# First full version of a fused cross-attention and LoRA feed-forward kernel: hand-synchronised engines, split fp16 matmuls, three phases sharing SBUF

A Trainium2 kernel in raw Bass, reviewed for correctness before it was run.

## The reference

~~~python
import numpy as np
import jax
import jax.numpy as jnp
def _softmax(x, axis=-1):
    return jax.nn.softmax(x, axis=axis)
def _gelu(x):
    return jax.nn.gelu(x, approximate=True)
def _silu(x):
    return jax.nn.silu(x)
def _sigmoid(x):
    return jax.nn.sigmoid(x)
def _layernorm(x, axis=-1, eps=1e-05):
    m = jnp.mean(x, axis=axis, keepdims=True)
    v = jnp.var(x, axis=axis, keepdims=True)
    return (x - m) / jnp.sqrt(v + eps)
def _scatter_add(tgt, idx, src, axis=0):
    return tgt.at[idx].add(src)
def _segment_sum(src, seg, n):
    return jax.ops.segment_sum(src, seg, n)
kernel_name = 'mk_xattn_ffn_d1_seqx_r2_356b4e'
def setup_inputs(seed: int=0):
    np.random.seed(seed)
    _w = jnp.asarray
    def _rec_inputs():
        import jax
        import jax.numpy as jnp
        _rk = jax.random.key(seed)
        x = -0.0003929 + 0.9999 * jax.random.normal(jax.random.fold_in(_rk, 1), (16, 256, 2048), jnp.float32)
        _lenS = 256 - jax.random.randint(jax.random.fold_in(_rk, 7), (16,), 0, max(1, 256 // 4) + 1, jnp.int32)
        _lenS2 = 256 - jax.random.randint(jax.random.fold_in(_rk, 8), (16,), 0, max(1, 256 // 4) + 1, jnp.int32)
        _ctx_1024P = jax.random.normal(jax.random.fold_in(_rk, 11), (16, 16, 512), jnp.float32)
        _ctx_1024c = jax.random.dirichlet(jax.random.fold_in(_rk, 511), 0.3 * jnp.ones((16,), jnp.float32), (16, 256))
        _ctx_1024t = jnp.einsum('bsk,bkd->bsd', _ctx_1024c, _ctx_1024P)
        _ctx_1024t = _ctx_1024t * jax.lax.rsqrt(jnp.mean(jnp.square(_ctx_1024t)) + 1e-12) * 0.953939
        ctx_1024 = -1.39393e-06 + 0.999914 * (_ctx_1024t + 0.3 * jax.random.normal(jax.random.fold_in(_rk, 611), (16, 256, 512), jnp.float32))
        return (x, ctx_1024)
    x, ctx_1024 = _rec_inputs()
    def _L0_xattn_setup():
        import jax, jax.numpy as jnp
        import numpy as np
        import math
        DIM_V = 256
        key = jax.random.key(seed)
        k1, k2, k3, k4, k5, k6 = jax.random.split(key, 6)
        B, C, N, M = (8, DIM_V, 2048, 512)
        pcd_up = jax.random.normal(k1, (B, C, N), dtype=jnp.float32)
        pcd_down = jax.random.normal(k2, (B, C, M), dtype=jnp.float32)
        s = 1.0 / math.sqrt(C)
        Wq = jax.random.normal(k3, (C, C), dtype=jnp.float32) * s
        Wk = jax.random.normal(k4, (C, C), dtype=jnp.float32) * s
        Wv = jax.random.normal(k5, (C, C), dtype=jnp.float32) * s
        Wskip = jax.random.normal(k6, (C, C), dtype=jnp.float32) * s
        return {'pcd_up': pcd_up, 'pcd_down': pcd_down, 'Wq': Wq, 'Wk': Wk, 'Wv': Wv, 'Wskip': Wskip}
    _L0_xattn_all = _L0_xattn_setup()
    _L0_xattn_in = {k: v for k, v in _L0_xattn_all.items() if k in ('Wq', 'Wk', 'Wv', 'Wskip')}
    del _L0_xattn_all
    def _L0_ffn_setup():
        import jax, jax.numpy as jnp
        import numpy as np
        B_, S, D_IN, D_OUT = (4, 1024, 2048, 2048)
        N, RANK, ALPHA = (8, 16, 32)
        SCALE = ALPHA / RANK
        key = jax.random.key(seed)
        kx, ka, kb, kw, kbias = jax.random.split(key, 5)
        x = jax.random.normal(kx, (B_, S, D_IN), dtype=jnp.float32)
        lora_A = jax.random.normal(ka, (N, RANK, D_IN), dtype=jnp.float32) * (1.0 / np.sqrt(D_IN))
        lora_B = jax.random.normal(kb, (N, D_OUT, RANK), dtype=jnp.float32) * (1.0 / np.sqrt(RANK))
        W = jax.random.normal(kw, (D_OUT, D_IN), dtype=jnp.float32) * (1.0 / np.sqrt(D_IN))
        bias = jax.random.normal(kbias, (D_OUT,), dtype=jnp.float32) * 0.01
        lora_weights = jnp.full((N,), 1.0 / N, dtype=jnp.float32)
        return {'x': x, 'lora_A': lora_A, 'lora_B': lora_B, 'W': W, 'bias': bias, 'lora_weights': lora_weights}
    _L0_ffn_all = _L0_ffn_setup()
    _L0_ffn_in = {k: v for k, v in _L0_ffn_all.items() if k in ('lora_A', 'lora_B', 'W', 'bias', 'lora_weights')}
    del _L0_ffn_all
    return {'x': x, 'ctx_1024': ctx_1024, 'L0_xattn_Wq': _L0_xattn_in['Wq'], 'L0_xattn_Wk': _L0_xattn_in['Wk'], 'L0_xattn_Wv': _L0_xattn_in['Wv'], 'L0_xattn_Wskip': _L0_xattn_in['Wskip'], 'L0_ffn_lora_A': _L0_ffn_in['lora_A'], 'L0_ffn_lora_B': _L0_ffn_in['lora_B'], 'L0_ffn_W': _L0_ffn_in['W'], 'L0_ffn_bias': _L0_ffn_in['bias'], 'L0_ffn_lora_weights': _L0_ffn_in['lora_weights']}
def reference(x, ctx_1024, L0_xattn_Wq, L0_xattn_Wk, L0_xattn_Wv, L0_xattn_Wskip, L0_ffn_lora_A, L0_ffn_lora_B, L0_ffn_W, L0_ffn_bias, L0_ffn_lora_weights):
    import jax
    import jax.numpy as jnp
    def _L0_xattn_ref(pcd_up, pcd_down, Wq, Wk, Wv, Wskip):
        import jax, jax.numpy as jnp
        import numpy as np
        import math
        DIM_V = 256
        q = jnp.einsum('oc,bcn->bon', Wq, pcd_up)
        k = jnp.einsum('oc,bcm->bom', Wk, pcd_down)
        v = jnp.einsum('oc,bcm->bom', Wv, pcd_down)
        C = q.shape[1]
        scale = jnp.sqrt(jnp.asarray(C, dtype=q.dtype))
        energy = jnp.einsum('bcn,bcm->bnm', q, k) / scale
        attention = jax.nn.softmax(energy, axis=-1)
        x = jnp.einsum('bnm,bcm->bcn', attention, v)
        skip = jnp.einsum('oc,bcn->bon', Wskip, pcd_up)
        return skip + x
    def _L0_ffn_ref(x, lora_A, lora_B, W, bias, lora_weights):
        import jax, jax.numpy as jnp
        import numpy as np
        B_, S, D_IN, D_OUT = (4, 1024, 2048, 2048)
        N, RANK, ALPHA = (8, 16, 32)
        SCALE = ALPHA / RANK
        h = jnp.einsum('bsd,nrd->nbsr', x, lora_A)
        coef = (SCALE * lora_weights)[:, None, None]
        lora_out = jnp.einsum('nbsr,nor->bso', h, lora_B * coef)
        base = jnp.einsum('bsd,od->bso', x, W) + bias
        return base + lora_out
    x = x + _L0_xattn_ref(_layernorm(x, axis=-1), ctx_1024, L0_xattn_Wq, L0_xattn_Wk, L0_xattn_Wv, L0_xattn_Wskip)
    x = x + _L0_ffn_ref(_layernorm(x, axis=-1), L0_ffn_lora_A, L0_ffn_lora_B, L0_ffn_W, L0_ffn_bias, L0_ffn_lora_weights)
    return x
_drawn_inputs = setup_inputs
def setup_inputs(seed=0):
    import zlib
    import numpy as np
    out = dict(_drawn_inputs(seed))
    spreads = {'L0_ffn_lora_weights': (0.125, 0.2)}
    factors = {'L0_ffn_bias': 8.0}
    for name, (base, spread) in spreads.items():
        noise = np.random.default_rng([zlib.crc32(name.encode()), seed]).standard_normal(out[name].shape)
        drawn = base * np.exp(spread * noise) if base else spread * noise
        out[name] = jnp.asarray(drawn.astype(out[name].dtype))
    for name, factor in factors.items():
        out[name] = (out[name] * factor).astype(out[name].dtype)
    return out
~~~

## The kernel

A first version; none has passed the check yet.

The kernel computes layernorm, cross-attention with a skip path, a second layernorm and a LoRA-augmented linear layer in one launch, with x1 kept in DRAM between the halves. Large products run as three fp16 passes over high and low halves, scaled by exact powers of two, to get near-fp32 accuracy at fp16 cost. Wq and Wk fold into one matrix, and the LoRA update folds into W before the feed-forward. All five engines are software-pipelined with explicit semaphores, and the attention buffers borrow the tail of the still-empty weight tensor.

~~~python
from collections import namedtuple
from contextlib import ExitStack
import concourse.bass as bass
from concourse import mybir
P = 128
NC = 512
EPS = 1e-5
LORA_SCALE = 2.0
XS = 2.0 ** 10
PS = 2.0 ** 14
TOP = 2.0 ** 14
TINY = 2.0 ** -100
ALU = mybir.AluOpType
ACT = mybir.ActivationFunctionType
AX_X = mybir.AxisListType.X
F16 = mybir.dt.float16
F32 = mybir.dt.float32
U32 = mybir.dt.uint32
ABSMAX = bass.bass_isa.ReduceOp.absmax
EXPONENT = 0x7F800000
Step = namedtuple("Step", "g b h p j")
def xattn_ffn(nc, x, ctx_, wq, wk, wvT, wskipT, lora_a, lora_bT, lora_w, wT, bias, x1, out):
    B, C, N = x.shape
    M = ctx_.shape[2]
    R = lora_a.shape[0]
    CT, MT, KT, OC = C // P, M // P, N // P, N // NC
    STEPS = N // NC
    NT = NC // P
    ROWS = B * C // P
    assert CT == 2 and M == NC and R == P and STEPS == 4 and B % 2 == 0 and ROWS % 2 == 0
    def step(b, h, p, j):
        return Step(STEPS * b + j, b, h, p, j)
    def after(s, n=1):
        for _ in range(n):
            if s.j < STEPS - 1:
                s = Step(s.g + 1, s.b, s.h, s.p, s.j + 1)
            else:
                s = Step(s.g + 1, s.b + 1, s.h + s.p, 1 - s.p, 0)
        return s
    def batches(eng, body):
        with eng.Fori(0, B // 2 - 1) as i:
            for p in range(2):
                for j in range(STEPS):
                    body(step(2 * i + p, i, p, j), 2)
        for p in range(2):
            for j in range(STEPS):
                body(step(B - 2 + p, B // 2 - 1, p, j), 1 - p)
    with ExitStack() as stack:
        def sb(name, shape, dt, where=None):
            return (where or stack).enter_context(nc.sbuf_tensor(name, shape, dt))
        def sem(name):
            return stack.enter_context(nc.semaphore(name))
        bank = [stack.enter_context(nc.psum_tensor(f"bank{i}", [P, NC], F32)) for i in range(8)]
        W = sb("W", [P, KT, 2, N], F16)
        def spare(k0, k1):
            return W[:, k0:k1].rearrange("p k s n -> p (k s n)").bitcast(F32)
        xbuf = [spare(KT - 4 + 2 * p, KT - 2 + 2 * p).rearrange("p (t n) -> p t n", t=CT) for p in range(2)]
        raw = spare(KT - 5, KT - 4).rearrange("p (v n) -> p v n", v=2)
        ident = sb("ident", [P, P], F32)
        lora_b_sb = sb("lora_b_sb", [P, N], F32)
        coef = sb("coef", [P, 1], F32)
        carrier = sb("carrier", [P, 1], F32)
        wmax = sb("wmax", [P, KT], F32)
        with ExitStack() as a:
            qk_w = sb("qk_w", [P, 2, CT, C], F32, a)
            mT = sb("mT", [P, CT, C], F32, a)
            wv_sb = sb("wv_sb", [P, CT, C], F32, a)
            wsk_raw = sb("wsk_raw", [P, CT, C], F32, a)
            wsk = sb("wsk", [P, 2, CT, C], F16, a)
            ctx_sb = sb("ctx_sb", [P, CT, M], F32, a)
            xn32 = sb("xn32", [P, CT, NC], F32, a)
            xn = sb("xn", [P, 2, 2, CT, NC], F16, a)
            kk = sb("kk", [P, 2, 2, CT, M], F16, a)
            vT = sb("vT", [P, 2, 2, MT, C], F16, a)
            prob = sb("prob", [P, NT, M], F32, a)
            pT = sb("pT", [P, 2, MT, NC], F16, a)
            skip32 = sb("skip32", [P, CT, NC], F32, a)
            stats = sb("stats", [P, CT, STEPS, 6], F32, a)
            mv = sb("mv", [P, 2, CT, 2], F32, a)
            veps = sb("veps", [P, CT], F32, a)
            half = sb("half", [P, CT], F32, a)
            rstd = sb("rstd", [P, 2, CT], F32, a)
            amax = sb("amax", [P, 2], F32, a)
            gmax = sb("gmax", [P, 2], F32, a)
            cmax = sb("cmax", [P, 2], F32, a)
            pow2 = sb("pow2", [P, 2], F32, a)
            unscale = sb("unscale", [P, 2], F32, a)
            kvscale = sb("kvscale", [P, 2], F32, a)
            escale = sb("escale", [P, 2], F32, a)
            vscale = sb("vscale", [P, 2], F32, a)
            wsk_sc = sb("wsk_sc", [P, 8], F32, a)
            rowmax = sb("rowmax", [P, NT], F32, a)
            nmax = sb("nmax", [P, NT], F32, a)
            rsum = sb("rsum", [P, NT], F32, a)
            rinv = sb("rinv", [P, NT], F32, a)
            KV_STEPS = 6
            ebank, sbank, abank = bank[0:4], bank[4:6], bank[6:8]
            w_in = sem("w_in")
            wv_in = sem("wv_in")
            lora_in = sem("lora_in")
            x_in = [[sem(f"x_in{p}{j}") for j in range(STEPS)] for p in range(2)]
            ctx_in = sem("ctx_in")
            x1_out = sem("x1_out")
            ident_zero, ident_ok = sem("ident_zero"), sem("ident_ok")
            half_ok, lora_b_ok = sem("half_ok"), sem("lora_b_ok")
            mT_done, mT_ok = sem("mT_done"), sem("mT_ok")
            wsk_max, wsk_all, wsk_step = sem("wsk_max"), sem("wsk_all"), sem("wsk_step")
            wsk_hi, wsk_lo = sem("wsk_hi"), sem("wsk_lo")
            bn_done, mv_done, veps_done = sem("bn_done"), sem("mv_done"), sem("veps_done")
            rstd_done = sem("rstd_done")
            kk_done, v_done = sem("kk_done"), sem("v_done")
            kk_raw, v_raw = sem("kk_raw"), sem("v_raw")
            kv_max, kv_all, kv_step = sem("kv_max"), sem("kv_all"), sem("kv_step")
            kv_hi, kv_lo = sem("kv_hi"), sem("kv_lo")
            xn_done, xn_hi, xn_lo = sem("xn_done"), sem("xn_hi"), sem("xn_lo")
            skip_done, skip_out, x1a = sem("skip_done"), sem("skip_out"), sem("x1a")
            att_done, x1b = sem("att_done"), sem("x1b")
            e_done, max_done, nmax_done = sem("e_done"), sem("max_done"), sem("nmax_done")
            exp_done, rinv_done, prob_done = sem("exp_done"), sem("rinv_done"), sem("prob_done")
            t_done, pT_hi, pT_lo = sem("t_done"), sem("pT_hi"), sem("pT_lo")
            x_v = x.rearrange("b (t p) n -> b p t n", p=P)
            x1_v = x1.rearrange("b (t p) n -> b p t n", p=P)
            ctx_v = ctx_.rearrange("b (t p) m -> b p t m", p=P)
            block = a.enter_context(nc.Block())
            @block.sync
            def _(sp):
                for b in range(2):
                    for j in range(STEPS):
                        cols = slice(j * NC, (j + 1) * NC)
                        sp.dma_start(xbuf[b][:, :, cols], x_v[b][:, :, cols]).then_inc(x_in[b][j], 16)
                sp.wait_ge(v_done, 1)
                sp.dma_start(ctx_sb[:], ctx_v[1]).then_inc(ctx_in, 16)
                def body(s, ahead):
                    cols = slice(s.j * NC, (s.j + 1) * NC)
                    sp.wait_ge(x1b, CT * (s.g + 1))
                    sp.dma_start(x1_v[s.b][:, :, cols], xbuf[s.p][:, :, cols]).then_inc(x1_out, 16)
                    sp.wait_ge(x1_out, 16 * (s.g + 1))
                    if ahead == 2:
                        sp.dma_start(xbuf[s.p][:, :, cols], x_v[s.b + 2][:, :, cols]).then_inc(x_in[s.p][s.j], 16)
                        if s.j == 0:
                            sp.wait_ge(v_done, s.b + 2)
                            sp.dma_start(ctx_sb[:], ctx_v[s.b + 2]).then_inc(ctx_in, 16)
                batches(sp, body)
            @block.scalar
            def _(act):
                act.dma_start(ctx_sb[:], ctx_v[0]).then_inc(ctx_in, 16)
                act.dma_start(qk_w[:, 0], wq.rearrange("(t p) c -> p t c", p=P)).then_inc(w_in, 16)
                act.dma_start(qk_w[:, 1], wk.rearrange("(t p) c -> p t c", p=P)).then_inc(w_in, 16)
                act.dma_start(wv_sb[:], wvT.rearrange("(t p) c -> p t c", p=P)).then_inc(wv_in, 16)
                act.dma_start(wsk_raw[:], wskipT.rearrange("(t p) c -> p t c", p=P)).then_inc(wv_in, 16)
                act.dma_start(lora_b_sb[:], lora_bT).then_inc(lora_in, 16)
                act.dma_start(coef[:], lora_w).then_inc(lora_in, 16)
                act.wait_ge(mT_done, CT)
                for t in range(CT):
                    last = act.activation(mT[:, t, :], sbank[t][:, 0:C], ACT.Copy)
                last.then_inc(mT_ok, 1)
                def keys_values_raw(b):
                    act.wait_ge(kk_done, b + 1)
                    for t in range(CT):
                        last = act.activation(raw[:, 0, t * M:(t + 1) * M], sbank[t][:, :], ACT.Copy)
                    last.then_inc(kk_raw, 1)
                    act.wait_ge(v_done, b + 1)
                    for t in range(2):
                        last = act.activation(raw[:, 1, t * NC:(t + 1) * NC], abank[t][:, :], ACT.Copy)
                    last.then_inc(v_raw, 1)
                def keys_values_hi(b, p):
                    act.wait_ge(kv_step, KV_STEPS * b + 4)
                    for v, dst in enumerate((kk, vT)):
                        act.activation(dst[:, p, 0].rearrange("p t n -> p (t n)"), raw[:, v, :], ACT.Copy,
                                       scale=kvscale[:, v:v + 1]).then_inc(kv_hi, 1)
                def exponentials(s):
                    for t in range(NT):
                        act.wait_ge(nmax_done, NT * s.g + t + 1)
                        act.activation(prob[:, t, :], ebank[t][:, :], ACT.Exp, bias=nmax[:, t:t + 1],
                                       scale=escale[:, s.p:s.p + 1], accum_out=rsum[:, t:t + 1]).then_inc(exp_done, 1)
                def xn_hi_of(s):
                    for t in range(CT):
                        act.wait_ge(xn_done, CT * s.g + t + 1)
                        act.activation(xn[:, s.j % 2, 0, t, :], xn32[:, t, :], ACT.Copy).then_inc(xn_hi, 1)
                first = step(0, 0, 0, 0)
                xn_hi_of(first)
                act.wait_ge(wsk_step, 4)
                act.activation(wsk[:, 0].rearrange("p t c -> p (t c)"), wsk_raw[:].rearrange("p t c -> p (t c)"),
                               ACT.Copy, scale=wsk_sc[:, 5:6]).then_inc(wsk_hi, 1)
                xn_hi_of(after(first))
                keys_values_raw(0)
                keys_values_hi(0, 0)
                exponentials(first)
                def body(s, ahead):
                    act.wait_ge(att_done, CT * s.g)
                    for t in range(NT):
                        act.wait_ge(t_done, NT * s.g + t + 1)
                        act.activation(pT[:, 0, :, t * P:(t + 1) * P],
                                       ebank[t][:, :].rearrange("p (m n) -> p m n", m=MT), ACT.Copy).then_inc(pT_hi, 1)
                    act.wait_ge(x1a, CT * s.g)
                    for t in range(CT):
                        act.wait_ge(skip_done, CT * s.g + t + 1)
                        act.activation(skip32[:, t, :], sbank[t][:, :], ACT.Copy,
                                       scale=wsk_sc[:, 6:7]).then_inc(skip_out, 1)
                    last = ahead == 0
                    if not (last and s.j == 3):
                        exponentials(after(s))
                    if not (last and s.j >= 2):
                        xn_hi_of(after(s, 2))
                    if ahead and s.j == 0:
                        keys_values_raw(s.b + 1)
                    if ahead and s.j == 2:
                        keys_values_hi(s.b + 1, 1 - s.p)
                batches(act, body)
            @block.gpsimd
            def _(pool):
                pool.memset(ident[:], 0.0).then_inc(ident_zero, 1)
                pool.wait_ge(ident_zero, 1)
                pool.affine_select(out=ident[:], in_=ident[:], compare_op=ALU.not_equal, fill=1.0, base=0,
                                   pattern=[[-1, P]], channel_multiplier=1).then_inc(ident_ok, 1)
                pool.memset(half[:], -0.5).then_inc(half_ok, 1)
                pool.wait_ge(half_ok, 1)
                def inverse_deviation(b, p):
                    pool.wait_ge(veps_done, b + 1)
                    pool.tensor_tensor(rstd[:, p, :], veps[:], half[:], ALU.pow).then_inc(rstd_done, 1)
                def keys_values_max():
                    pool.partition_all_reduce(gmax[:], amax[:], P, ABSMAX).then_inc(kv_all, 1)
                def normalised_lo(s):
                    for t in range(CT):
                        pool.wait_ge(xn_hi, CT * s.g + t + 1)
                        pool.tensor_tensor(xn[:, s.j % 2, 1, t, :], xn32[:, t, :], xn[:, s.j % 2, 0, t, :],
                                           ALU.subtract).then_inc(xn_lo, 1)
                first = step(0, 0, 0, 0)
                inverse_deviation(0, 0)
                normalised_lo(first)
                pool.wait_ge(wsk_max, 1)
                pool.partition_all_reduce(wsk_sc[:, 1:2], wsk_sc[:, 0:1], P, ABSMAX).then_inc(wsk_all, 1)
                normalised_lo(after(first))
                pool.wait_ge(kv_max, 2)
                keys_values_max()
                def body(s, ahead):
                    last = ahead == 0
                    cols = slice(s.j * NC, (s.j + 1) * NC)
                    for t in range(CT):
                        pool.wait_ge(skip_out, CT * s.g + t + 1)
                        pool.tensor_tensor(xbuf[s.p][:, t, cols], xbuf[s.p][:, t, cols], skip32[:, t, :],
                                           ALU.add).then_inc(x1a, 1)
                    if not (last and s.j >= 2):
                        normalised_lo(after(s, 2))
                    if ahead and s.j == 1:
                        pool.wait_ge(kv_max, 2 * (s.b + 2))
                        inverse_deviation(s.b + 1, 1 - s.p)
                        keys_values_max()
                batches(pool, body)
            @block.vector
            def _(dve):
                def chunk_stats(b, h, p, j):
                    dve.wait_ge(x_in[p][j], 16 * (h + 1))
                    for t in range(CT):
                        dve.bn_stats(stats[:, t, j, :], xbuf[p][:, t, j * NC:(j + 1) * NC]).then_inc(bn_done, 1)
                def batch_stats(b, p):
                    dve.wait_ge(bn_done, CT * STEPS * (b + 1))
                    dve.memset(carrier[:], 0.0)
                    for t in range(CT):
                        dve.bn_aggr(mv[:, p, t, :], stats[:, t].rearrange("p j s -> p (j s)")).then_inc(mv_done, 1)
                    dve.wait_ge(mv_done, CT * (b + 1))
                    dve.tensor_scalar(veps[:], mv[:, p, :, 1], EPS, XS ** -2, ALU.add, ALU.mult).then_inc(veps_done, 1)
                def normalise(s):
                    dve.wait_ge(rstd_done, s.b + 1)
                    dve.wait_ge(xn_lo, CT * s.g)
                    for t in range(CT):
                        dve.tensor_scalar(xn32[:, t, :], xbuf[s.p][:, t, s.j * NC:(s.j + 1) * NC],
                                          mv[:, s.p, t, 0:1], rstd[:, s.p, t:t + 1],
                                          ALU.subtract, ALU.mult).then_inc(xn_done, 1)
                def keys_values_amax(b):
                    for v, ready in enumerate((kk_raw, v_raw)):
                        dve.wait_ge(ready, b + 1)
                        dve.tensor_reduce(amax[:, v:v + 1], raw[:, v, :], AX_X, ALU.max,
                                          apply_absolute_value=True).then_inc(kv_max, 1)
                def keys_values_scales(b, p):
                    k = KV_STEPS * b
                    dve.wait_ge(kv_all, b + 1)
                    dve.tensor_scalar(cmax[:], gmax[:], TINY, None, ALU.max).then_inc(kv_step, 1)
                    dve.wait_ge(kv_step, k + 1)
                    dve.tensor_scalar(pow2[:].bitcast(U32), cmax[:].bitcast(U32), EXPONENT, None,
                                      ALU.bitwise_and).then_inc(kv_step, 1)
                    dve.wait_ge(kv_step, k + 2)
                    dve.tensor_scalar(unscale[:], pow2[:], 1.0 / TOP, None, ALU.mult).then_inc(kv_step, 1)
                    dve.wait_ge(kv_step, k + 3)
                    dve.reciprocal(kvscale[:], unscale[:]).then_inc(kv_step, 1)
                    dve.tensor_scalar(escale[:, p:p + 1], unscale[:, 0:1], 1.0 / (XS * C ** 0.5), None,
                                      ALU.mult).then_inc(kv_step, 1)
                    dve.tensor_scalar(vscale[:, p:p + 1], unscale[:, 1:2], 1.0 / PS, None,
                                      ALU.mult).then_inc(kv_step, 1)
                    dve.wait_ge(kv_step, k + KV_STEPS)
                def keys_values_lo(b, p):
                    for v, dst in enumerate((kk, vT)):
                        dve.wait_ge(kv_hi, 2 * b + v + 1)
                        hi, lo = (dst[:, p, q].rearrange("p t n -> p (t n)") for q in range(2))
                        dve.scalar_tensor_tensor(out=lo, in0=raw[:, v, :], scalar=kvscale[:, v:v + 1], in1=hi,
                                                 op0=ALU.mult, op1=ALU.subtract).then_inc(kv_lo, 1)
                def negated_max(s, t):
                    dve.wait_ge(e_done, NT * s.g + t + 1)
                    dve.tensor_reduce(rowmax[:, t:t + 1], ebank[t][:, :], AX_X, ALU.max).then_inc(max_done, 1)
                    dve.wait_ge(max_done, NT * s.g + t + 1)
                    dve.tensor_scalar(nmax[:, t:t + 1], rowmax[:, t:t + 1], escale[:, s.p:s.p + 1], -1.0,
                                      ALU.mult, ALU.mult).then_inc(nmax_done, 1)
                def probabilities(s, t):
                    dve.wait_ge(exp_done, NT * s.g + t + 1)
                    dve.reciprocal(rinv[:, t:t + 1], rsum[:, t:t + 1]).then_inc(rinv_done, 1)
                    dve.wait_ge(rinv_done, NT * s.g + t + 1)
                    dve.tensor_scalar(prob[:, t, :], prob[:, t, :], rinv[:, t:t + 1], PS,
                                      ALU.mult, ALU.mult).then_inc(prob_done, 1)
                def softmax(s):
                    negated_max(s, 0)
                    negated_max(s, 1)
                    for t in range(NT):
                        if t + 2 < NT:
                            negated_max(s, t + 2)
                        probabilities(s, t)
                for j in range(STEPS):
                    chunk_stats(0, 0, 0, j)
                batch_stats(0, 0)
                first = step(0, 0, 0, 0)
                normalise(first)
                dve.wait_ge(wv_in, 32)
                dve.tensor_reduce(wsk_sc[:, 0:1], wsk_raw[:].rearrange("p t c -> p (t c)"), AX_X, ALU.max,
                                  apply_absolute_value=True).then_inc(wsk_max, 1)
                dve.wait_ge(wsk_all, 1)
                dve.tensor_scalar(wsk_sc[:, 2:3], wsk_sc[:, 1:2], TINY, None, ALU.max).then_inc(wsk_step, 1)
                dve.wait_ge(wsk_step, 1)
                dve.tensor_scalar(wsk_sc[:, 3:4].bitcast(U32), wsk_sc[:, 2:3].bitcast(U32), EXPONENT, None,
                                  ALU.bitwise_and).then_inc(wsk_step, 1)
                dve.wait_ge(wsk_step, 2)
                dve.tensor_scalar(wsk_sc[:, 4:5], wsk_sc[:, 3:4], 1.0 / TOP, None, ALU.mult).then_inc(wsk_step, 1)
                dve.wait_ge(wsk_step, 3)
                dve.tensor_scalar(wsk_sc[:, 6:7], wsk_sc[:, 4:5], 1.0 / XS, None, ALU.mult).then_inc(wsk_lo, 1)
                dve.reciprocal(wsk_sc[:, 5:6], wsk_sc[:, 4:5]).then_inc(wsk_step, 1)
                normalise(after(first))
                dve.wait_ge(wsk_hi, 1)
                dve.scalar_tensor_tensor(out=wsk[:, 1].rearrange("p t c -> p (t c)"),
                                         in0=wsk_raw[:].rearrange("p t c -> p (t c)"), scalar=wsk_sc[:, 5:6],
                                         in1=wsk[:, 0].rearrange("p t c -> p (t c)"),
                                         op0=ALU.mult, op1=ALU.subtract).then_inc(wsk_lo, 1)
                keys_values_amax(0)
                keys_values_scales(0, 0)
                keys_values_lo(0, 0)
                dve.wait_ge(lora_in, 32)
                dve.tensor_scalar(lora_b_sb[:], lora_b_sb[:], coef[:, 0:1], LORA_SCALE,
                                  ALU.mult, ALU.mult).then_inc(lora_b_ok, 1)
                softmax(first)
                def body(s, ahead):
                    last = ahead == 0
                    cols = slice(s.j * NC, (s.j + 1) * NC)
                    for t in range(NT):
                        dve.wait_ge(pT_hi, NT * s.g + t + 1)
                        dve.tensor_tensor(pT[:, 1, :, t * P:(t + 1) * P],
                                          ebank[t][:, :].rearrange("p (m n) -> p m n", m=MT),
                                          pT[:, 0, :, t * P:(t + 1) * P], ALU.subtract).then_inc(pT_lo, 1)
                    if ahead and s.j == 3:
                        keys_values_lo(s.b + 1, 1 - s.p)
                    if not (last and s.j >= 2):
                        dve.wait_ge(skip_done, CT * (s.g + 1))
                        normalise(after(s, 2))
                    if not (last and s.j == 3):
                        softmax(after(s))
                    if ahead and s.j < 2:
                        for j in (2 * s.j, 2 * s.j + 1):
                            chunk_stats(s.b + 1, s.h + s.p, 1 - s.p, j)
                    if ahead and s.j == 1:
                        batch_stats(s.b + 1, 1 - s.p)
                        keys_values_amax(s.b + 1)
                    for t in range(CT):
                        dve.wait_ge(att_done, CT * s.g + t + 1)
                        dve.wait_ge(x1a, CT * s.g + t + 1)
                        dve.scalar_tensor_tensor(out=xbuf[s.p][:, t, cols], in0=abank[t][:, :],
                                                 scalar=vscale[:, s.p:s.p + 1], in1=xbuf[s.p][:, t, cols],
                                                 op0=ALU.mult, op1=ALU.add).then_inc(x1b, 1)
                    if ahead and s.j == 1:
                        keys_values_scales(s.b + 1, 1 - s.p)
                batches(dve, body)
            @block.tensor
            def _(pe):
                def three_passes(dst, lhs, rhs, k, n):
                    pe.matmul(dst, lhs[0], rhs[0], start=(k == 0), stop=False)
                    pe.matmul(dst, lhs[0], rhs[1], start=False, stop=False)
                    return pe.matmul(dst, lhs[1], rhs[0], start=False, stop=(k == n - 1))
                def keys(b):
                    pe.wait_ge(ctx_in, 16 * (b + 1))
                    for t in range(CT):
                        for k in range(CT):
                            mm = pe.matmul(sbank[t][:, :], mT[:, k, t * P:(t + 1) * P], ctx_sb[:, k, :],
                                           start=(k == 0), stop=(k == CT - 1))
                    mm.then_inc(kk_done, 1)
                def values(b):
                    for m in range(MT):
                        for k in range(CT):
                            mm = pe.matmul(abank[m // 2][:, (m % 2) * C:(m % 2 + 1) * C],
                                           ctx_sb[:, k, m * P:(m + 1) * P], wv_sb[:, k, :],
                                           start=(k == 0), stop=(k == CT - 1))
                    mm.then_inc(v_done, 1)
                def energies(s, first=False):
                    pe.wait_ge(xn_lo, CT * (s.g + 1))
                    pe.wait_ge(kv_lo, 2 * s.b + 1)
                    for t in range(NT):
                        if not first:
                            pe.wait_ge(pT_lo, NT * (s.g - 1) + t + 1)
                        for k in range(CT):
                            mm = three_passes(ebank[t][:, :],
                                              [xn[:, s.j % 2, q, k, t * P:(t + 1) * P] for q in range(2)],
                                              [kk[:, s.p, q, k, :] for q in range(2)], k, CT)
                        mm.then_inc(e_done, 1)
                pe.wait_ge(w_in, 32)
                for t in range(CT):
                    for k in range(CT):
                        mm = pe.matmul(sbank[t][:, 0:C], qk_w[:, 1, k, t * P:(t + 1) * P], qk_w[:, 0, k, :],
                                       start=(k == 0), stop=(k == CT - 1))
                    mm.then_inc(mT_done, 1)
                pe.wait_ge(mT_ok, 1)
                pe.wait_ge(wv_in, 32)
                keys(0)
                values(0)
                first = step(0, 0, 0, 0)
                energies(first, True)
                pe.wait_ge(ident_ok, 1)
                pe.wait_ge(wsk_lo, 2)
                def body(s, ahead):
                    for t in range(NT):
                        pe.wait_ge(prob_done, NT * s.g + t + 1)
                        for m in range(MT):
                            mm = pe.transpose(ebank[t][:, m * P:(m + 1) * P], prob[:, t, m * P:(m + 1) * P], ident[:])
                        mm.then_inc(t_done, 1)
                    pe.wait_ge(skip_out, CT * s.g)
                    if s.j == 1:
                        pe.wait_ge(kk_raw, s.b + 1 + (ahead > 0))
                    for t in range(CT):
                        for k in range(CT):
                            mm = three_passes(sbank[t][:, :],
                                              [wsk[:, q, k, t * P:(t + 1) * P] for q in range(2)],
                                              [xn[:, s.j % 2, q, k, :] for q in range(2)], k, CT)
                        mm.then_inc(skip_done, 1)
                    if ahead or s.j < 3:
                        energies(after(s))
                    pe.wait_ge(pT_lo, NT * (s.g + 1))
                    pe.wait_ge(kv_lo, 2 * s.b + 2)
                    pe.wait_ge(x1b, CT * s.g)
                    if s.j == 1:
                        pe.wait_ge(v_raw, s.b + 1 + (ahead > 0))
                    for t in range(CT):
                        for m in range(MT):
                            mm = three_passes(abank[t][:, :],
                                              [vT[:, s.p, q, m, t * P:(t + 1) * P] for q in range(2)],
                                              [pT[:, q, m, :] for q in range(2)], m, MT)
                        mm.then_inc(att_done, 1)
                    if ahead and s.j == 0:
                        pe.wait_ge(skip_out, CT * (s.g + 1))
                        keys(s.b + 1)
                        pe.wait_ge(x1b, CT * (s.g + 1))
                        values(s.b + 1)
                batches(pe, body)
        with ExitStack() as w:
            stage = sb("stage", [P, 2, N], F32, w)
            lora_a_sb = sb("lora_a_sb", [P, 2, P], F32, w)
            wrow = sb("wrow", [P, 2, 4], F32, w)
            stage_in = [sem(f"stage_in{u}") for u in range(2)]
            lora_done, lora_added = sem("lora_done"), sem("lora_added")
            wrow_step, w_hi, w_lo = sem("wrow_step"), sem("w_hi"), sem("w_lo")
            W_STEPS = 5
            block = w.enter_context(nc.Block())
            def tiles(eng, body):
                with eng.Fori(0, KT // 2) as i:
                    for u in range(2):
                        body(2 * i + u, i, u)
            @block.sync
            def _(sp):
                def load(kt, u):
                    sp.dma_start(stage[:, u, :], wT[kt]).then_inc(stage_in[u], 16)
                    sp.dma_start(lora_a_sb[:, u, :], lora_a[:, bass.ts(kt, P)]).then_inc(stage_in[u], 16)
                load(0, 0)
                load(1, 1)
                with sp.Fori(0, KT // 2 - 1) as i:
                    for u in range(2):
                        sp.wait_ge(w_lo, 2 * i + u + 1)
                        load(2 * i + u + 2, u)
            @block.tensor
            def _(pe):
                pe.wait_ge(skip_out, CT * STEPS * B)
                pe.wait_ge(x1b, CT * STEPS * B)
                def body(kt, i, u):
                    pe.wait_ge(stage_in[u], 32 * (i + 1))
                    pe.wait_ge(lora_added, OC * kt)
                    for o in range(OC):
                        pe.matmul(bank[4 * u + o][:, :], lora_a_sb[:, u, :], lora_b_sb[:, o * NC:(o + 1) * NC],
                                  start=True, stop=True).then_inc(lora_done, 1)
                tiles(pe, body)
            @block.vector
            def _(dve):
                def body(kt, i, u):
                    dve.wait_ge(stage_in[u], 32 * (i + 1))
                    for o in range(OC):
                        dve.wait_ge(lora_done, OC * kt + o + 1)
                        cols = slice(o * NC, (o + 1) * NC)
                        dve.tensor_tensor(stage[:, u, cols], bank[4 * u + o][:, :], stage[:, u, cols],
                                          ALU.add).then_inc(lora_added, 1)
                    k = W_STEPS * kt
                    dve.wait_ge(lora_added, OC * (kt + 1))
                    dve.tensor_reduce(wrow[:, u, 0:1], stage[:, u, :], AX_X, ALU.max,
                                      apply_absolute_value=True).then_inc(wrow_step, 1)
                    dve.wait_ge(wrow_step, k + 1)
                    dve.tensor_scalar(wrow[:, u, 1:2], wrow[:, u, 0:1], TINY, None, ALU.max).then_inc(wrow_step, 1)
                    dve.wait_ge(wrow_step, k + 2)
                    dve.tensor_scalar(wmax[:, bass.ds(kt, 1)].bitcast(U32), wrow[:, u, 1:2].bitcast(U32), EXPONENT,
                                      None, ALU.bitwise_and).then_inc(wrow_step, 1)
                    dve.wait_ge(wrow_step, k + 3)
                    dve.tensor_scalar(wrow[:, u, 2:3], wmax[:, bass.ds(kt, 1)], 1.0 / TOP, None,
                                      ALU.mult).then_inc(wrow_step, 1)
                    dve.wait_ge(wrow_step, k + 4)
                    dve.reciprocal(wrow[:, u, 3:4], wrow[:, u, 2:3]).then_inc(wrow_step, 1)
                    dve.wait_ge(w_hi, kt + 1)
                    dve.scalar_tensor_tensor(out=W[:, bass.ds(kt, 1), 1, :].rearrange("p k n -> p (k n)"),
                                             in0=stage[:, u, :], scalar=wrow[:, u, 3:4],
                                             in1=W[:, bass.ds(kt, 1), 0, :].rearrange("p k n -> p (k n)"),
                                             op0=ALU.mult, op1=ALU.subtract).then_inc(w_lo, 1)
                tiles(dve, body)
            @block.scalar
            def _(act):
                def body(kt, i, u):
                    act.wait_ge(wrow_step, W_STEPS * (kt + 1))
                    act.activation(W[:, bass.ds(kt, 1), 0, :].rearrange("p k n -> p (k n)"), stage[:, u, :],
                                   ACT.Copy, scale=wrow[:, u, 3:4]).then_inc(w_hi, 1)
                tiles(act, body)
        with ExitStack() as f:
            xt = sb("xt", [P, 2, N], F32, f)
            yn = sb("yn", [P, N], F32, f)
            yT = sb("yT", [P, 2, 2, KT, P], F16, f)
            bias_sb = sb("bias_sb", [P, N], F32, f)
            stats = sb("stats2", [P, OC, 6], F32, f)
            mv = sb("mv2", [P, 2], F32, f)
            veps = sb("veps2", [P, 1], F32, f)
            half = sb("half2", [P, 1], F32, f)
            rstd = sb("rstd2", [P, 1], F32, f)
            fold = sb("fold", [P, KT], F32, f)
            top = sb("top", [P, 4], F32, f)
            mbank, tbank = bank[0:4], bank[4:8]
            xt_in = [sem(f"xt_in{u}") for u in range(2)]
            bias_in = sem("bias_in")
            out_done = sem("out_done")
            half_ok, top_max, top_all, top_step = (sem(n) for n in ("half2_ok", "top_max", "top_all", "top_step"))
            fold_ok = sem("fold_ok")
            bn_done, mv_done, veps_done, rstd_done = (sem(n) for n in ("bn2", "mv2_done", "veps2_done", "rstd2_done"))
            yn_done, biased = sem("yn_done"), sem("biased")
            t_done, y_hi, y_lo = sem("t2_done"), sem("y_hi"), sem("y_lo")
            mm_done, result = sem("mm_done"), sem("result")
            x1_r = x1.rearrange("b (t p) n -> (b t) p n", p=P)
            out_r = out.rearrange("b (t p) n -> (b t) p n", p=P)
            HALF = N // 2
            block = f.enter_context(nc.Block())
            def rows(eng, body):
                with eng.Fori(0, ROWS // 2 - 1) as i:
                    for u in range(2):
                        body(2 * i + u, i, u, 2)
                for u in range(2):
                    body(ROWS - 2 + u, ROWS // 2 - 1, u, 1 - u)
            @block.sync
            def _(sp):
                sp.wait_ge(w_lo, KT)
                sp.dma_start(xt[:, 0, :], x1_r[0]).then_inc(xt_in[0], 16)
                sp.dma_start(xt[:, 1, :], x1_r[1]).then_inc(xt_in[1], 16)
                sp.dma_start(bias_sb[:], bias.partition_broadcast(P)).then_inc(bias_in, 16)
                def body(r, i, u, ahead):
                    for q in range(2):
                        sp.wait_ge(result, OC * r + 2 * (q + 1))
                        sp.dma_start(out_r[r][:, q * HALF:(q + 1) * HALF],
                                     xt[:, u, q * HALF:(q + 1) * HALF]).then_inc(out_done, 16)
                    sp.wait_ge(out_done, 32 * (r + 1))
                    if ahead == 2:
                        sp.dma_start(xt[:, u, :], x1_r[r + 2]).then_inc(xt_in[u], 16)
                rows(sp, body)
            @block.gpsimd
            def _(pool):
                pool.wait_ge(w_lo, KT)
                pool.memset(half[:], -0.5).then_inc(half_ok, 1)
                pool.wait_ge(half_ok, 1)
                pool.wait_ge(top_max, 1)
                pool.partition_all_reduce(top[:, 1:2], top[:, 0:1], P, ABSMAX).then_inc(top_all, 1)
                def prepare(r):
                    pool.wait_ge(veps_done, r + 1)
                    pool.tensor_tensor(rstd[:], veps[:], half[:], ALU.pow).then_inc(rstd_done, 1)
                def add_bias(r, u):
                    pool.wait_ge(yn_done, r + 1)
                    pool.tensor_tensor(xt[:, u, :], xt[:, u, :], bias_sb[:], ALU.add).then_inc(biased, 1)
                prepare(0)
                pool.wait_ge(bias_in, 16)
                add_bias(0, 0)
                def body(r, i, u, ahead):
                    if ahead:
                        prepare(r + 1)
                        add_bias(r + 1, 1 - u)
                rows(pool, body)
            @block.vector
            def _(dve):
                dve.tensor_reduce(top[:, 0:1], wmax[:], AX_X, ALU.max).then_inc(top_max, 1)
                dve.wait_ge(top_all, 1)
                dve.reciprocal(top[:, 2:3], top[:, 1:2]).then_inc(top_step, 1)
                dve.tensor_scalar(top[:, 3:4], top[:, 1:2], 1.0 / (TOP * XS), None, ALU.mult).then_inc(top_step, 1)
                dve.wait_ge(top_step, 2)
                dve.tensor_scalar(fold[:], wmax[:], top[:, 2:3], None, ALU.mult).then_inc(fold_ok, 1)
                def normalise(r, i, u):
                    dve.wait_ge(xt_in[u], 16 * (i + 1))
                    for o in range(OC):
                        dve.bn_stats(stats[:, o, :], xt[:, u, o * NC:(o + 1) * NC]).then_inc(bn_done, 1)
                    dve.wait_ge(bn_done, OC * (r + 1))
                    dve.memset(carrier[:], 0.0)
                    dve.bn_aggr(mv[:], stats[:].rearrange("p o s -> p (o s)")).then_inc(mv_done, 1)
                    dve.wait_ge(mv_done, r + 1)
                    dve.tensor_scalar(veps[:], mv[:, 1:2], EPS, XS ** -2, ALU.add, ALU.mult).then_inc(veps_done, 1)
                    dve.wait_ge(rstd_done, r + 1)
                    dve.wait_ge(t_done, 4 * r)
                    dve.tensor_scalar(yn[:], xt[:, u, :], mv[:, 0:1], rstd[:, 0:1],
                                      ALU.subtract, ALU.mult).then_inc(yn_done, 1)
                def transposed_lo(r, u):
                    for k in range(KT):
                        if k % 4 == 0:
                            dve.wait_ge(y_hi, KT * r + k + 4)
                        dve.scalar_tensor_tensor(out=yT[:, u, 1, k, :], in0=tbank[k // 4][:, (k % 4) * P:(k % 4 + 1) * P],
                                                 scalar=fold[:, k:k + 1], in1=yT[:, u, 0, k, :],
                                                 op0=ALU.mult, op1=ALU.subtract).then_inc(y_lo, 1)
                def add_product(r, u, pair):
                    for o in (2 * pair, 2 * pair + 1):
                        cols = slice(o * NC, (o + 1) * NC)
                        dve.wait_ge(mm_done, OC * r + o + 1)
                        dve.scalar_tensor_tensor(out=xt[:, u, cols], in0=mbank[o][:, :], scalar=top[:, 3:4],
                                                 in1=xt[:, u, cols], op0=ALU.mult, op1=ALU.add).then_inc(result, 1)
                normalise(0, 0, 0)
                dve.wait_ge(fold_ok, 1)
                transposed_lo(0, 0)
                def body(r, i, u, ahead):
                    if ahead:
                        normalise(r + 1, i + u, 1 - u)
                    dve.wait_ge(biased, r + 1)
                    add_product(r, u, 0)
                    if ahead:
                        transposed_lo(r + 1, 1 - u)
                    add_product(r, u, 1)
                rows(dve, body)
            @block.scalar
            def _(act):
                def transposed_hi(r, u):
                    for k in range(KT):
                        if k % 4 == 0:
                            act.wait_ge(t_done, 4 * r + k // 4 + 1)
                        act.activation(yT[:, u, 0, k, :], tbank[k // 4][:, (k % 4) * P:(k % 4 + 1) * P], ACT.Copy,
                                       scale=fold[:, k:k + 1]).then_inc(y_hi, 1)
                act.wait_ge(fold_ok, 1)
                transposed_hi(0, 0)
                def body(r, i, u, ahead):
                    if ahead:
                        transposed_hi(r + 1, 1 - u)
                rows(act, body)
            @block.tensor
            def _(pe):
                def transposes(r):
                    pe.wait_ge(yn_done, r + 1)
                    pe.wait_ge(y_lo, KT * r)
                    for k in range(KT):
                        mm = pe.transpose(tbank[k // 4][:, (k % 4) * P:(k % 4 + 1) * P], yn[:, k * P:(k + 1) * P], ident[:])
                        if k % 4 == 3:
                            mm.then_inc(t_done, 1)
                def products(r, u, pair):
                    cols = [slice(o * NC, (o + 1) * NC) for o in (2 * pair, 2 * pair + 1)]
                    dst = [mbank[2 * pair + q][:, :] for q in range(2)]
                    pe.wait_ge(result, OC * r)
                    for k in range(KT):
                        hi, lo = yT[:, u, 0, k, :], yT[:, u, 1, k, :]
                        for q in range(2):
                            pe.matmul(dst[q], hi, W[:, k, 0, cols[q]], start=(k == 0), stop=False)
                        for q in range(2):
                            pe.matmul(dst[q], hi, W[:, k, 1, cols[q]], start=False, stop=False)
                        for q in range(2):
                            mm = pe.matmul(dst[q], lo, W[:, k, 0, cols[q]], start=False, stop=(k == KT - 1))
                            if k == KT - 1:
                                mm.then_inc(mm_done, 1)
                transposes(0)
                def body(r, i, u, ahead):
                    pe.wait_ge(y_lo, KT * (r + 1))
                    products(r, u, 0)
                    if ahead:
                        transposes(r + 1)
                    products(r, u, 1)
                rows(pe, body)
def kernel(x, ctx_1024, L0_xattn_Wq, L0_xattn_Wk, L0_xattn_Wv, L0_xattn_Wskip, L0_ffn_lora_A, L0_ffn_lora_B,
           L0_ffn_W, L0_ffn_bias, L0_ffn_lora_weights):
    import numpy as np
    import concourse.bacc as bacc
    from concourse.bass_utils import run_bass_kernel_spmd
    c = np.ascontiguousarray
    n_lora, rank, d_in = L0_ffn_lora_A.shape
    d_out = L0_ffn_W.shape[0]
    ins = {
        "x": c(x), "ctx": c(ctx_1024), "wq": c(L0_xattn_Wq), "wk": c(L0_xattn_Wk),
        "wvT": c(np.transpose(L0_xattn_Wv)), "wskipT": c(np.transpose(L0_xattn_Wskip)),
        "lora_a": c(np.reshape(L0_ffn_lora_A, (n_lora * rank, d_in))),
        "lora_bT": c(np.reshape(np.transpose(L0_ffn_lora_B, (0, 2, 1)), (n_lora * rank, d_out))),
        "lora_w": c(np.reshape(np.repeat(L0_ffn_lora_weights, rank), (n_lora * rank, 1))),
        "wT": c(np.reshape(np.transpose(L0_ffn_W), (d_in // P, P, d_out))),
        "bias": c(L0_ffn_bias),
    }
    nc = bacc.Bacc("TRN2", target_bir_lowering=False, num_devices=1)
    aps = [nc.dram_tensor(f"in_{k}", a.shape, mybir.dt.from_np(a.dtype), kind="ExternalInput").ap()
           for k, a in ins.items()]
    x1 = nc.dram_tensor("x1", x.shape, F32, kind="Internal").ap()
    out = nc.dram_tensor("out_x", x.shape, F32, kind="ExternalOutput").ap()
    xattn_ffn(nc, *aps, x1, out)
    r = run_bass_kernel_spmd(nc, [{f"in_{k}": a for k, a in ins.items()}], core_ids=[0])
    return r.results[0]["out_x"]
~~~

## The check

The check is the build for the chip, then a run in the instruction-level simulator with its race detector on. The run must end, and the outputs must be finite and agree with the reference within bounds. The ways it can end:

A. it passes
B. a data race: two accesses to the same memory (SBUF, PSUM or DRAM) that nothing orders, a PSUM bank conflict among them
C. a semaphore race: a wait that different increments can meet, or an increment or clear that is not ordered with a wait and can change what the wait sees
D. deadlock or hang: instructions wait on each other for ever, whether the build finds the cycle, the simulator stops, or the run times out
E. NaN or inf turns up in an output or on the way
F. wrong values: finite, but they differ from the reference by more than the check allows
G. a read of memory that was never written or still holds another tile's data, or an access out of bounds
H. the build refuses the kernel: no space, an operand or instruction that the hardware rules do not allow, or a check of the builder such as low-precision accumulation
I. the chip stops the program with an error

## The review, before the run

**SBUF space.** W takes 128 KiB per partition, the other permanent tensors about 8.6 KiB, and the attention tensors 64 KiB plus under 1.5 KiB of small ones. That is roughly 202 KiB, against the roughly 208 KiB that the Trainium skill's SBUF page leaves usable. It fits only because `xbuf` and `raw` live in W[11:16]. The sizes match: 16 KiB per `xbuf`, 8 KiB for `raw`. PSUM is exactly eight banks.

**Phase hand-over.**
- `stage` overlays qk_w through ctx_sb. SP has already waited for the last `x1b`, which implies every PE read, and for the last `x1_out`.
- W[11:16] is overwritten only through the chain SP load, PE, DVE, ACT, so it follows the final x1 store.
- The feed-forward phase starts with `sp.wait_ge(w_lo, KT)`, and Pool has the same wait. PE inherits the order through `xt_in`, `yn_done` and `y_lo`.
- x1 is stored and reloaded by SP with the wait between.

**Attention buffers.**
- `xn` slot j%2: ACT refills it for g+2 after `xn_done`, which DVE signals only after `dve.wait_ge(skip_done, CT * (s.g + 1))`. Both PE readers of step g are finished.
- `xn32`: `dve.wait_ge(xn_lo, CT * s.g)` covers both readers.
- `prob`: ACT has waited for `t_done` of the previous step.
- `pT`: ACT starts with `act.wait_ge(att_done, CT * s.g)`.
- `raw`: keys(b+1) follows PE's wait for `kv_lo` 2b+2, so the old contents have been read.
- `kk`/`vT` slot 1-p: filled at j=2 and j=3 of b, after batch b-1 has ended.
- `skip32`, `veps`, `rstd`, `amax` and `gmax` each have a returning wait.
- `lora_b_ok` is never waited on, but the final `x1b` follows that write on DVE and PE waits for it.

**PSUM.**
- ebank[t] passes PE, DVE, ACT, PE, ACT, DVE, each handoff by semaphore per t. The next energies wait for `pT_lo`.
- sbank is shared by skip and keys. `skip_out` and `kk_raw` at j=1 guard it.
- abank is guarded by `x1b` and `v_raw`.
- Two values groups share a bank, but one finishes before the next starts. The PSUM page says a start clears bits, not data.
- In the feed-forward, DVE reads a tbank only after ACT has finished its four slices.

**Counts.** `batches` gives 7×2+2 = 16 batches. Each x_in reaches 16×8, `ctx_in` 16×16, and `skip_out` and `x1b` 128 = CT·STEPS·B. Rows give 15×2+2 = 32, with 16 loads per xt slot. When several DMAs share one count, the wait asks for their full total (`w_in` 32, `stage_in` 32(i+1), `out_done` 32(r+1)).

**Deadlock.** The tightest place is j=0/1. ACT blocks in keys_values_raw(b+1) on PE's values, which need `x1b` of g. DVE reaches that without needing ACT again, because exponentials(g+1) precede the block. At j=1 Pool issues `x1a` and `normalised_lo` before it waits for `kv_max`. DVE signals `kv_max` before it waits for `kv_all`. At j=3 DVE writes `kv_lo` before the softmax whose energies need it. No cycle found. The tail guards agree across engines.

**Same-engine order.** The small-scalar chains use `kv_step`, `wsk_step` and `wrow_step` between dependent DVE operations.

**Layout and numerics.** mT is (Wk^T Wq) in the orientation keys needs. Transposes, skip, values and LoRA shapes agree. Scaled operands stay below 2·2^14 = 32768, xn near 5·2^10, and PS·p at most 2^14, all inside fp16. `escale`, `vscale`, `wsk_sc[:, 6:7]` and `top[:, 3:4]` undo the scales exactly. TINY prevents a zero divisor. Every read is preceded by a write.

**Least trust.** Builder acceptance comes first: the integer immediate in `ALU.bitwise_and` on a `bitcast(U32)` view, and `W[:, bass.ds(kt, 1), 1, :].rearrange("p k n -> p (k n)")` with a register index. The merged k has size one, and both should hold. Register pressure from many distinct wait expressions in the loops is the other open point.

Chances: A 0.63, B 0.08, C 0.03, D 0.05, E 0.02, F 0.05, G 0.02, H 0.11, I 0.01.
Forecast: A

## The result

The version passed the check.

## Why

One passing run is shown, with no earlier try and no run with a part removed. The orderings below are read from the code; each slip named is an inference, not run.

**Borrowed weight space.** `xbuf` and `raw` are views of W[11:16]. SP stores every x1 chunk and then executes `sp.wait_ge(x1_out, 16 * (s.g + 1))` before it loads `stage`. ACT and DVE write W only after data from that load. The same wait puts the x1 store ahead of the later reload.

**`xn` and `xn32`.** DVE starts normalising for g+2 only after `dve.wait_ge(skip_done, CT * (s.g + 1))`. PE issues energies(g) before skip(g), so that count covers both PE readers of slot g%2. `dve.wait_ge(xn_lo, CT * s.g)` frees the single `xn32` from ACT and Pool. ACT, which refills the slot, also waits on `skip_done` for both halves of skip(g) before its xn_hi of g+2, so DVE's wait is not the slot's sole guard.

**Shared PSUM.** The Trainium skill's "PSUM — Partial Sum Buffer" says two engines on one bank and quadrant collide even when both only read. In the feed-forward, ACT and DVE both read `tbank`. `dve.wait_ge(y_hi, KT * r + k + 4)` at every fourth k holds DVE until ACT has finished all four slices of the bank. With k + 1 there, the two could read different slices of one bank at once. In attention, DVE reads the energies in ebank[t] before ACT does, with `nmax_done` between them, and reads the transposes there after `pT_hi`. Keys borrow sbank after `skip_out`, values borrow abank after `x1b`, and `kk_raw` and `v_raw` give the banks back at j=1.

**Groups in one bank.** Two values groups share each abank. The first has finished before the second starts, so clearing the bits leaves its data intact.

**The crossing at j=0.** In code order ACT runs exponentials(g+1), xn_hi of g+2, then keys_values_raw(b+1). PE runs attention g, waits for `x1b` of g, then runs values(b+1). DVE runs softmax(g+1) before x1b of g. ACT has therefore served DVE before it blocks on PE, and no cycle closes at this crossing. If keys_values_raw stood before the exponentials, ACT would wait for PE, PE for DVE, and DVE for ACT.

**Tails.** `batches` gives 7·2+2 = 16 batches, so `skip_out` and `x1b` end at 2·4·16 = 128, which PE awaits before the LoRA matmuls. The `ahead > 0` term in the `kk_raw` and `v_raw` waits drops for the final batch, which has no successor. Left in, it would ask for a seventeenth increment.

**Numbers.** Masking with EXPONENT gives the largest power of two at most equal to the maximum, so scaled operands stay below 2·2^14 = 32768, inside fp16. `escale`, `vscale`, `wsk_sc[:, 6:7]` and `top[:, 3:4]` undo the scales. `fold` on y cancels the per-row scale on W.

The evidence does not give the margin to the check's bounds. No run shows whether any wait is redundant, including those that a barrier at a block's end might cover.

## On a chip

The pass leaves open the chip's own `Exp` results: the skill page on ScalarE measures up to 165 ULP for exp, and nothing shown compares that with the simulator. A bank collision on the chip raises an error and can return wrong data, per the PSUM page; from the code the engines sharing a bank are ordered by semaphores. No chip run and no timing is shown.

## The review in hindsight

The forecast was right. The deciding step was tracing the j=0/1 crossing in code order, with "exponentials(g+1) precede the block", together with checking the attention phase's shared banks for a returning wait. The note that DVE reads a `tbank` only after ACT has finished its four slices closed the subtlest collision.

One flaw is real: "Every read is preceded by a write" is stated more broadly than the work shown for it.

The doubts about `ALU.bitwise_and` on a `bitcast(U32)` view and about the register-indexed `rearrange` were reasonable, since no printed page settles whether the builder takes them. The build accepted both, and it also disposed of the register-pressure question. The review counted SBUF and PSUM but not semaphores. The code creates 81, well under the 256 of the hardware.

## What to carry to other kernels

When two engines read one quadrant of a PSUM bank, make the second wait for the first's last access to that bank and quadrant, because reads of different columns collide too. When buffers borrow the space of a later tensor, follow the chain from the last access to them, by DMA or by an engine, to the first write of that tensor. In a software pipeline, list each engine's steps in code order at the trip where a shared bank is lent out, and check that an engine about to block has already served those it will wait on. Recount the waits for the peeled last trips separately.
